# A change to a kernel

A Trainium2 kernel in raw Bass. Each change is traced through the code before it is run; then its result is given, and at the end why.

## The inputs

The reference program's inputs, by name, type and shape:

~~~text
x: float32 [256, 768]
src: int32 [4096]
dst: int32 [4096]
edge_type_3: int32 [4096]
L0_gnn_query_embs: float32 [8, 64, 768]
L0_gnn_W_rel1: float32 [3, 768, 768]
L0_gnn_W_root1: float32 [768, 768]
L0_gnn_b1: float32 [768]
L0_gnn_W_rel2: float32 [3, 768, 768]
L0_gnn_W_root2: float32 [768, 768]
L0_gnn_b2: float32 [768]
L0_gnn_Wg: float32 [768, 1536]
L0_gnn_bg: float32 [768]
L0_gnn_Wq: float32 [768, 1536]
L0_gnn_bq: float32 [768]
L0_ffn_Wr: float32 [768, 8]
L0_ffn_br: float32 [8]
L0_ffn_Wgu: float32 [8, 768, 1536]
L0_ffn_bgu: float32 [8, 1536]
L0_ffn_Wd: float32 [8, 768, 768]
L0_ffn_bd: float32 [8, 768]
L1_gnn_W1: float32 [1024, 768]
L1_gnn_att_src1: float32 [8, 128]
L1_gnn_att_dst1: float32 [8, 128]
L1_gnn_b1: float32 [1024]
L1_gnn_W2: float32 [768, 1024]
L1_gnn_att_src2: float32 [1, 768]
L1_gnn_att_dst2: float32 [1, 768]
L1_gnn_b2: float32 [768]
L1_ffn_norm1_w: float32 [768]
L1_ffn_Wq: float32 [768, 768]
L1_ffn_Wk: float32 [768, 768]
L1_ffn_Wv: float32 [768, 768]
L1_ffn_Wo: float32 [768, 768]
L1_ffn_norm2_w: float32 [768]
L1_ffn_gate_w: float32 [8, 768]
L1_ffn_Weg: float32 [8, 384, 768]
L1_ffn_Weu: float32 [8, 384, 768]
L1_ffn_Wed: float32 [8, 768, 384]
L1_ffn_Wsg: float32 [768, 768]
L1_ffn_Wsu: float32 [768, 768]
L1_ffn_Wsd: float32 [768, 768]
L2_gnn_W1: float32 [3, 768, 768]
L2_gnn_q1: float32 [768, 4]
L2_gnn_k1: float32 [768, 4]
L2_gnn_b1: float32 [768]
L2_gnn_W2: float32 [3, 768, 768]
L2_gnn_q2: float32 [768, 1]
L2_gnn_k2: float32 [768, 1]
L2_gnn_b2: float32 [768]
L2_ffn_gate_w: float32 [16, 768]
L2_ffn_shared_wg: float32 [2, 768, 384]
L2_ffn_shared_wu: float32 [2, 768, 384]
L2_ffn_shared_wd: float32 [2, 384, 768]
L2_ffn_wg: float32 [16, 768, 384]
L2_ffn_wu: float32 [16, 768, 384]
L2_ffn_wd: float32 [16, 384, 768]
L3_gnn_W: float32 [768, 768]
L3_gnn_b: float32 [768]
L3_ffn_phi: float32 [768, 64, 1]
L3_ffn_scale: float32 [1]
L3_ffn_w1: float32 [64, 768, 384]
L3_ffn_b1: float32 [64, 384]
L3_ffn_w2: float32 [64, 384, 768]
L3_ffn_b2: float32 [64, 768]
~~~

## The kernel

This version passes the check below. Parts that the changes do not touch are left out, as marked.

~~~python
from contextlib import ExitStack, contextmanager
import concourse.bass as bass
from concourse import mybir
F32 = mybir.dt.float32
F32R = mybir.dt.float32r
BF16 = mybir.dt.bfloat16
I32 = mybir.dt.int32
U32 = mybir.dt.uint32
ALU = mybir.AluOpType
ACT = mybir.ActivationFunctionType
AX_X = mybir.AxisListType.X
P = 128
N = 256
T = N // P
D = 768
K = D // P
# ... lines 17 to 40 left out
SMALL = {}
# ... lines 42 to 83 left out
def build(nc, x_in, edges, query, small_in, bias_in, bd_in, phi_in, slot_b1_in, slot_b2_in, stream, out):
    with ExitStack() as ctx:
# ... lines 86 to 97 left out
        rows = sb("rows", [P, T, D])
# ... lines 99 to 102 left out
        ident = sb("ident", [P, P])
# ... lines 104 to 213 left out
        psum = ctx.enter_context(nc.psum_tensor("psum", [P, 8, 512], F32))
# ... lines 215 to 225 left out
        root_asked, root_ready = sem("root_asked"), sem("root_ready")
# ... lines 227 to 260 left out
        phi_squared, phi_summed, phi_ready, slot_logits_done, soft_ready, soft_turned, soft_copied = (
            sem(n) for n in ("phi_squared", "phi_summed", "phi_ready", "slot_logits_done", "soft_ready",
                             "soft_turned", "soft_copied"))
# ... lines 264 to 290 left out
        flat_rows = rows[:].rearrange("p t d -> p (t d)")
# ... lines 292 to 301 left out
        def _(sp):
# ... lines 303 to 316 left out
        def _(pool):
            seen = Counts()
            pool.memset(ident[:], 0.0).then_inc(pool_wrote, 1)
            pool.wait_ge(pool_wrote, seen.upto(pool_wrote))
            pool.affine_select(out=ident[:], in_=ident[:], compare_op=ALU.not_equal, fill=1.0, base=0,
# ... lines 322 to 329 left out
                at, width = BIAS_AT[n], BIAS_ROWS[n]
                pool.dma_start(bias[:, 0:width], bias_in[:, at:at + width].broadcast_to([P, width]))\
                    .then_inc(bias_landed, 16)
            def sum_chunk(c, chunk):
                nodes = GROUP - BIASED
                by_node = flat_gate[:, bass.ds(c * GROUP + BIASED, nodes)].unsqueeze(2).broadcast_to([P, nodes, L])
                by_query = query_gate[:].rearrange("p k q -> p (k q)")[:, bass.ds(c * L, L)]\
                    .unsqueeze(1).broadcast_to([P, nodes, L])
                pool.tensor_tensor(chunk[:, BIASED:, :], by_node, by_query, ALU.add).then_inc(chunk_summed, 1)
            load_bias(0)
            pool.wait_ge(query_high_ready, seen.upto(query_high_ready))
            pool.tensor_tensor(query_low[:], query_cols[:], query_high[:].bitcast(F32), ALU.subtract)\
                .then_inc(query_split, 1)
            for layer in range(2):
                pool.wait_ge(gate_hidden_ready, seen.upto(gate_hidden_ready, 6 + 1 if layer == 0 else 1))
                chunk = [chunk_buffer(q, ALPHA_AT[layer]) for q in range(CHUNK_RING)]
                for c in range(CHUNK_RING):
                    if c == 2:
                        pool.wait_ge(gate_hidden_ready, seen.upto(gate_hidden_ready, 2))
                    sum_chunk(c, chunk[c])
                with seen.loop(pool, CHUNKS // CHUNK_RING - 1, {chunk_reduced: CHUNK_RING}) as i:
                    for s in range(CHUNK_RING):
                        pool.wait_ge(chunk_reduced, seen.upto(chunk_reduced))
                        sum_chunk(i * CHUNK_RING + (CHUNK_RING + s), chunk[s])
                seen.upto(chunk_reduced, CHUNK_RING)
                load_bias(layer + 1)
            pool.wait_ge(arena_free, seen.upto(arena_free))
            pool.dma_start(bd_rows[:], bd_in).then_inc(bd_landed, 16)
            for n in range(3, len(BIAS_ROWS)):
                load_bias(n)
            pool.wait_ge(arena_free, seen.upto(arena_free))
            pool.dma_start(phi[:], phi_in).then_inc(slots_landed, 16)
            pool.dma_start(slot_b1[:], slot_b1_in).then_inc(slots_landed, 16)
            pool.dma_start(slot_b2[:], slot_b2_in).then_inc(slots_landed, 16)
        @block.tensor
        def _(pe):
            seen = Counts()
            place = [0]
            def signal(what, n=1):
                pe.matmul(psum[0:2, 7, 508:510], tiny[:], tiny[:], start=True, stop=True).then_inc(what, n)
            def piece(turn=None, ahead=0):
                n = place[0] + ahead
                pe.wait_ge(ring_taken, n + 1 if turn is None else turn * RING + (n + 1))
                return high[n % RING], low[n % RING]
            def use(n=1):
                place[0] += n
            TERMS = ((0, 0), (0, 1), (1, 0))
            def product_rows(source, pieces, width, first=True, last=True, fresh=None):
                end = pieces[-1][1] - 1
                for k0, k1 in pieces:
                    weights = piece()
                    for k in range(k0, k1):
                        if fresh is not None and k % 2 == 0:
                            pe.wait_ge(fresh, seen.upto(fresh))
                        for t in range(T):
                            for n, (a, b) in enumerate(TERMS):
                                for j, c, size in row_parts(width):
                                    at = (k - k0) * width + c
                                    mm = pe.matmul(row_bank(t, j, size), source[a][:, k, node_tile(t)],
                                                   weights[b][:, at:at + size],
                                                   start=first and k == 0 and n == 0 and opens(t, j, size),
                                                   stop=last and k == end and n == 2, skip_group_check=True)
                    mm.then_inc(piece_used, 1)
                    use()
                if last:
                    signal(rows_done, 1)
            def product_cols(source, n, tile, done, fresh=None):
                for half in range(2):
                    weights = piece()
                    for f in range(3):
                        for k in range(K):
                            if fresh is not None and half == 0 and f == 0 and k % 2 == 0:
                                pe.wait_ge(fresh, seen.upto(fresh))
                            for m, (a, b) in enumerate(TERMS):
                                mm = pe.matmul(tile(3 * half + f),
                                               weights[b][:, k * HALF + f * P:k * HALF + (f + 1) * P],
                                               source[a][:, k, 0:n], start=k == 0 and m == 0,
                                               stop=k == K - 1 and m == 2)
                        if f == 2:
                            mm.then_inc(piece_used, 1)
                        if n == 512 or (3 * half + f) % 2 == 1:
                            signal(done)
# ... lines 412 to 417 stand in the diff
                        mm = pe.transpose(flat[:, k * N + t * P:k * N + (t + 1) * P],
                                          source[:, t, k * P:(k + 1) * P], ident[:])
                    if k % 2 == 1:
                        mm.then_inc(turned, 1)
            def await_cols(tiles=K):
                pe.wait_ge(cols_ready, seen.upto(cols_ready, tiles // 2))
            def turn_cols_back(source):
                for t in range(T):
                    for k in range(K):
                        at = t * D + k * P
                        mm = pe.transpose(flat[:, at:at + P], source[:, k, node_tile(t)], ident[:])
                        if (at + P) % 512 == 0:
                            mm.then_inc(turned_back, 1)
            pe.wait_ge(constants_ready, seen.upto(constants_ready, 3))
            pe.wait_ge(ones_ready, seen.upto(ones_ready))
            def count_edges():
                def tile(q, first, last):
                    pe.wait_ge(hot_ready, seen.upto(hot_ready))
                    for t in range(T):
                        for j, c, n in row_parts(REL * N):
                            mm = pe.matmul(row_bank(t, j, n), src_hot[q][:, node_tile(t)], key_hot[q][:, c:c + n],
                                           start=first and opens(t, j, n), stop=last, skip_group_check=True)
                    mm.then_inc(hot_used, 1)
                tile(0, True, False)
                tile(1, False, False)
                with seen.loop(pe, EDGE_TILES // 2 - 2, {hot_ready: 2}):
                    tile(0, False, False)
                    tile(1, False, False)
                tile(0, False, False)
                tile(1, False, True)
                signal(counted, 1)
                pe.wait_ge(raw_ready, seen.upto(raw_ready))
            def sum_counts():
                for j, c, n in row_parts(REL * N):
                    for t in range(T):
                        mm = pe.matmul(psum[:, 6 + j, 0:n], ones[:], raw_counts[:, t, c:c + n],
                                       start=t == 0, stop=t == T - 1)
                mm.then_inc(degree_done, 1)
                for t in range(T):
                    for r in range(REL):
                        for s in range(T):
                            at = t * REL * N + r * N + s * P
                            mm = pe.transpose(flat[:, at:at + P], raw_counts[:, s, r * N + t * P:r * N + (t + 1) * P],
                                              ident[:])
                mm.then_inc(counts_turned, 1)
            def l0_gnn():
                count_edges()
                pe.wait_ge(small_landed, seen.upto(small_landed, 16))
                pe.wait_ge(query_split, seen.upto(query_split))
                product_cols((query_high, query_low), B * L, lambda f: psum[:, f, 0:512], tile_done)
                pe.wait_ge(gate_hidden_ready, seen.upto(gate_hidden_ready, 6))
                sum_counts()
                pe.wait_ge(counts_ready, seen.upto(counts_ready))
                split_cols = (cols_high, cols_low)
                for layer in range(2):
                    assert place[0] == ROOT_AT[layer]
                    if layer == 0:
                        turn_rows(rows)
                        await_cols()
                    else:
                        pe.wait_ge(rows_back, seen.upto(rows_back, 3))
                    def aggregate_nodes(r):
                        for f in range(K):
                            for s in range(T):
                                mm = pe.matmul(col_tile(f), rows[:, s, f * P:(f + 1) * P],
                                               mean_counts[:, s, r * N:(r + 1) * N], start=s == 0, stop=s == T - 1)
                            if f % 2 == 1:
                                mm.then_inc(aggregated, 1)
                    halves = ((0, 3), (3, 6))
                    if layer == 1:
                        aggregate_nodes(0)
                    product_rows(split_cols, halves, D, last=False, fresh=cols_split)
                    if layer == 0:
                        pe.wait_ge(mean_counts_ready, seen.upto(mean_counts_ready))
                        aggregate_nodes(0)
                    for r in range(REL):
                        pe.wait_ge(aggregate_ready, seen.upto(aggregate_ready, 3))
                        if r + 1 < REL:
                            aggregate_nodes(r + 1)
                        product_rows((aggregate_high[r % 2], aggregate_low[r % 2]), halves, D, first=False,
                                     last=r == REL - 1)
                    turn_rows(rows)
# ... lines 500 to 503 left out
                    def fold(q):
                        pe.wait_ge(chunk_weighted, seen.upto(chunk_weighted))
                        for s in range(L // 16):
                            mm = pe.matmul(psum[:, q, 0:(GROUP - WHOLE) * 16]
                                           .rearrange("p (n l) -> p n l", n=GROUP - WHOLE), ident[:],
# ... lines 509 to 520 left out
                    for half in range(2):
                        for part, source in enumerate((split_cols, (attended_high, attended_low))):
                            weights = piece()
                            for f in range(3):
                                to = 3 * half + f
                                for k in range(K):
                                    if half == 0 and part == 1 and f == 0 and k % 2 == 0:
                                        pe.wait_ge(attended_split, seen.upto(attended_split))
                                    for m, (a, b) in enumerate(TERMS):
                                        opening = part == 0 and k == 0 and m == 0 and to not in (1, 5)
                                        mm = pe.matmul(col_tile(to),
                                                       weights[b][:, k * HALF + f * P:k * HALF + (f + 1) * P],
                                                       source[a][:, k, :], start=opening,
# ... lines 534 to 541 left out
            def experts(layer):
# ... lines 543 to 545 left out
                turn_rows(rows)
                await_cols()
                at, _ = SMALL[f"router{layer}"]
# ... lines 549 to 596 left out
                def add_biases():
                    pe.wait_ge(combine_ready, seen.upto(combine_ready))
                    for t in range(T):
                        mm = pe.transpose(psum[0:count, 7, t * P:(t + 1) * P], combine[:, t, 0:count], ident[:])
# ... lines 601 to 633 left out
            def edge_layer(n):
# ... lines 635 to 637 left out
                tiles = out_width // P
                source = (wide_high, wide_low) if n == 1 else (cols_high, cols_low)
                messages = message_rows(layer)
                turn_rows(wide_rows if n == 1 else rows, 8 if n == 1 else K)
                await_cols(8 if n == 1 else K)
                at, _ = SMALL[layer["att"]]
                for r in range(rel + 1):
                    if r > 0:
                        pe.wait_ge(rows_ready, seen.upto(rows_ready))
                    if r < rel:
                        product_rows(source, layer["pieces"], out_width, fresh=cols_split if r == 0 else None)
                    if r > 0:
                        turn_rows(messages[:, r - 1], tiles, awaited=True)
                        await_cols(tiles)
                        for t in range(T):
                            for k in range(tiles):
                                to = (t * rel + r - 1) * 16
                                mm = pe.matmul(psum[:, 7, to:to + 2 * heads], wide_cols[:, k, node_tile(t)],
                                               small[:, at + k * 2 * heads:at + (k + 1) * 2 * heads],
                                               start=k == 0, stop=k == tiles - 1)
# ... lines 658 to 660 left out
                for t in range(T):
                    mm = pe.transpose(psum[0:count, 7, t * P:(t + 1) * P], keys[:, t, 0:count], ident[:])
# ... lines 663 to 665 left out
                def pick_keys(i):
# ... lines 667 to 669 left out
                    for r in range(rel):
                        at = i % 2 * 1024 + r * N
                        row = r * heads + h
                        mm = pe.matmul(flat[:, at:at + N], ident[:, row:row + 1].broadcast_to([P, P]), key_rows[:],
                                       start=True, stop=True)
                    mm.then_inc(picked, 1)
                def turn_edges(i):
                    pe.wait_ge(edge_weighted, seen.upto(edge_weighted))
                    for m in range(rel * T):
                        at = 4 * 512 + m * P
                        mm = pe.transpose(flat[:, at:at + P], edge_exp[i % 2][:, m * P:(m + 1) * P], ident[:])
# ... lines 681 to 691 left out
                        for m in range(rel * T):
                            r, s = divmod(m, T)
                            mm = pe.matmul(psum[:, bank, 0:size], edge_turned[i % 2][:, m, :],
                                           messages[:, r, s, h * width + c:h * width + c + size],
                                           start=m == 0, stop=m == rel * T - 1)
                    mm.then_inc(mixed, 1)
                last = len(items)
                for s in range(last + 3):
                    if s < last:
                        pick_keys(s)
                    if 0 <= s - 3 < last:
                        mix(s - 3)
                    if 0 <= s - 2 < last:
                        turn_edges(s - 2)
                pe.wait_ge(lifted, seen.upto(lifted, 2))
                pe.wait_ge(stored, seen.upto(stored, 1 if width > 512 else 2))
            def self_attention():
                split_cols = (cols_high, cols_low)
                turn_rows(normed)
                await_cols()
                product_cols(split_cols, N, col_tile, tile_done, fresh=cols_split)
                pe.wait_ge(heads_ready, seen.upto(heads_ready, 3))
                product_cols(split_cols, N, col_tile, tile_done)
                product_rows(split_cols, ((0, 3), (3, 6)), D)
                pe.wait_ge(heads_ready, seen.upto(heads_ready, 3))
                pe.wait_ge(rows_ready, seen.upto(rows_ready))
                def scores(h):
                    if h >= 2:
                        pe.wait_ge(probs_exp, seen.upto(probs_exp))
                    for t in range(T):
                        mm = pe.matmul(psum[:, h % 2, t * N:(t + 1) * N], head_q[:, h // 2, node_tile(t)],
                                       head_k[h % 2][:, h // 2, :], start=True, stop=True)
                    mm.then_inc(scored, 1)
                def turn_probs(h):
                    pe.wait_ge(probs_ready, seen.upto(probs_ready))
                    for s in range(T):
                        for t in range(T):
                            mm = pe.transpose(psum[:, 2 + h % 2, s * N + t * P:s * N + (t + 1) * P],
                                              probs[h % 3][:, t, s * P:(s + 1) * P], ident[:])
                    mm.then_inc(probs_done, 1)
                def mix_values(h):
                    pe.wait_ge(probs_copied, seen.upto(probs_copied))
                    if h >= 2:
                        pe.wait_ge(context_ready, seen.upto(context_ready))
                    for s in range(T):
                        mm = pe.matmul(psum[:, 4 + h % 2, 0:N], values[:, s, h // 2 * P:(h // 2 + 1) * P],
                                       probs_turned[h % 2][:, s, :], start=s == 0, stop=s == T - 1)
                    mm.then_inc(context_done, 1)
                for s in range(HEADS + 3):
                    if s < HEADS:
                        scores(s)
                    if 0 <= s - 2 < HEADS:
                        turn_probs(s - 2)
                    if 0 <= s - 3 < HEADS:
                        mix_values(s - 3)
                pe.wait_ge(probs_exp, seen.upto(probs_exp, 2))
                pe.wait_ge(context_ready, seen.upto(context_ready, 2))
                product_rows((context_high, context_low), ((0, 3), (3, 6)), D, fresh=cols_split)
            def l1_gnn():
                edge_layer(0)
                edge_layer(1)
            def l1_ffn():
                self_attention()
                experts(1)
            def l2_gnn():
                edge_layer(2)
                edge_layer(3)
            def l3_gnn():
                turn_rows(rows)
                await_cols()
                product_rows((cols_high, cols_low), ((0, 3), (3, 6)), D, fresh=cols_split)
                pe.wait_ge(phi_squared, seen.upto(phi_squared))
                for k in range(K):
                    mm = pe.matmul(psum[:, 7, 0:SLOTS], ones[:], phi_squares[:, k, :], start=k == 0, stop=k == K - 1)
                mm.then_inc(phi_summed, 1)
                pe.wait_ge(rows_ready, seen.upto(rows_ready))
                for t in range(T):
                    for j, c, n in row_parts(D):
                        for s in range(T):
                            mm = pe.matmul(apart_bank(t, j, n), loop_counts[:, s, node_tile(t)], rows[:, s, c:c + n],
                                           start=s == 0, stop=s == T - 1)
                    mm.then_inc(rows_done, 1)
            def l3_ffn():
                turn_rows(rows)
                await_cols()
                pe.wait_ge(phi_ready, seen.upto(phi_ready))
                for t in range(T):
                    for k in range(K):
                        pe.matmul(psum[:, 3, t * SLOTS:(t + 1) * SLOTS], cols[:, k, node_tile(t)], phi[:, k, :],
                                  start=k == 0, stop=k == K - 1)
                for k in range(K):
                    mm = pe.matmul(psum[0:SLOTS, 4, 0:N], phi[:, k, :], cols[:, k, :], start=k == 0, stop=k == K - 1)
                mm.then_inc(slot_logits_done, 1)
                pe.wait_ge(soft_ready, seen.upto(soft_ready))
                for t in range(T):
                    pe.transpose(psum[0:SLOT_PAIR, 5, t * P:(t + 1) * P],
                                 mixing_pair[:, t].rearrange("p h n -> p (h n)"), ident[:])
                    mm = pe.transpose(psum[:, 6, t * SLOTS:(t + 1) * SLOTS], dispatch[:, node_tile(t)],
                                      ident[0:SLOTS, 0:SLOTS])
                mm.then_inc(soft_turned, 1)
                pe.wait_ge(soft_copied, seen.upto(soft_copied))
                for f in range(K):
                    for s in range(T):
                        mm = pe.matmul(psum[:, 7, f * SLOTS:(f + 1) * SLOTS], rows[:, s, f * P:(f + 1) * P],
                                       dispatch_rows[:, s, :], start=s == 0, stop=s == T - 1)
                mm.then_inc(slot_in_done, 1)
                def slot_products(tiles, width):
                    def one(q, first=False, last=False):
                        pe.wait_ge(mask_ready, seen.upto(mask_ready))
                        for k in range(tiles):
                            for weights in (high, low):
                                for j, c, n in row_parts(width):
                                    at = k * width + c
                                    mm = pe.matmul(psum[:, 3 + j, 0:n], slot_mask[q][:, k, :],
                                                   weights[q][:, at:at + n],
                                                   start=first and k == 0 and weights is high,
                                                   stop=last and k == tiles - 1 and weights is low)
                        mm.then_inc(piece_used, 1)
                    start = place[0]
                    one(start % RING, first=True)
                    with seen.loop(pe, (SLOTS - 4) // RING, {mask_ready: RING}):
                        for a in range(RING):
                            one((start + 1 + a) % RING)
                    for a in range(SLOTS - 3, SLOTS):
                        one((start + a) % RING, last=a == SLOTS - 1)
                    use(SLOTS)
                assert place[0] == SLOTS_AT and (SLOTS - 4) % RING == 0
                slot_products(K, SLOT_HIDDEN)
                signal(slot_sums_done, 1)
                pe.wait_ge(slot_sums_ready, seen.upto(slot_sums_ready))
                for k in range(3):
                    mm = pe.matmul(psum[:, 5, k * SLOTS:(k + 1) * SLOTS], slot_sum[:, k * P:(k + 1) * P],
                                   slot_fold[:], start=True, stop=True)
                mm.then_inc(slot_folded, 1)
                slot_products(3, D)
                signal(slot_out_done, 1)
                pe.wait_ge(slot_out_ready, seen.upto(slot_out_ready))
                for t in range(T):
                    for j, c, n in row_parts(D):
                        mm = pe.matmul(row_bank(t, j, n), mixing_cols[:, node_tile(t)], slot_out[:, c:c + n],
                                       start=opens(t, j, n), stop=True, skip_group_check=True)
                mm.then_inc(rows_done, 1)
            for stage in (l0_gnn, lambda: experts(0), l1_gnn, l1_ffn, l2_gnn, lambda: experts(2), l3_gnn,
                          l3_ffn)[:STOP]:
                stage()
        @block.scalar
        def _(act):
            seen = Counts()
            act.dma_start(edge_ints[:], edges).then_inc(edges_landed, 16)
            act.dma_start(small[:], small_in).then_inc(small_landed, 16)
            act.dma_start(query_cols[:], query).then_inc(query_landed, 16)
            act.wait_ge(small_landed, seen.upto(small_landed, 16))
            place = [0]
            def take_high(turn=None, ahead=0):
                n = place[0] + ahead
                slot, rounds = n % RING, n // RING + 1
                if n >= RING:
                    act.wait_ge(piece_used, n - RING + 1 if turn is None else turn * RING + (n - RING + 1))
                act.wait_ge(piece_landed[slot], 16 * rounds if turn is None else turn * 16 + 16 * rounds)
                for half in HALVES:
                    act.activation(high[slot][:, half], ring[slot][:, half], ACT.Copy).then_inc(high_ready, 1)
                if turn is None:
                    place[0] += 1
            def catch_up(at):
                while place[0] < at:
                    take_high()
            def take_root(n, p=P):
                act.wait_ge(root_asked, seen.upto(root_asked))
                act.activation(root[0:p, 0:n], root[0:p, 0:n], ACT.Sqrt).then_inc(root_ready, 1)
            def split_cols(source, to, b):
                act.activation(to[:, 2 * b:2 * b + 2, :], source[:, 2 * b:2 * b + 2, :], ACT.Copy)\
                    .then_inc(cols_high_ready, 1)
            def copy_turned(target, tiles=K, relu=False, scale=None, parts=None):
# ... lines 865 to 868 left out
                for b in range(tiles // 2):
# ... lines 870 to 882 left out
                if parts is not None:
                    split(tiles // 2 - 1, copied)
# ... lines 885 to 951 left out
            def experts(layer):
# ... lines 953 to 956 left out
                def squash_gate():
                    for last, tiles in ((0, slice(0, 2)), (1, slice(2, 3))):
                        to = squash[:, tiles, :].rearrange("p f n -> p (f n)")
                        if layer == 0:
                            act.wait_ge(gate_clipped, seen.upto(gate_clipped))
                            of = gate_part[:, tiles, :].rearrange("p f n -> p (f n)")
# ... lines 963 to 995 left out
            def edge_layer(n):
                layer = EDGE_LAYERS[n]
                rel, heads, width = layer["rel"], layer["heads"], layer["width"]
                tiles = heads * width // P
# ... lines 1000 to 1006 left out
                if rel == 1:
                    catch_up(EDGES_AT[n] + 6)
                    copy_turned(wide_cols, tiles)
                else:
                    for at in (7, 9, 9):
                        catch_up(EDGES_AT[n] + at)
                        copy_turned(wide_cols, tiles)
# ... lines 1014 to 1125 left out
        def _(dve):
# ... lines 1127 to 1141 left out
            def split_cols(source, parts, tiles=K):
                for b in range(tiles // 2):
                    two = slice(2 * b, 2 * b + 2)
                    dve.wait_ge(cols_high_ready, seen.upto(cols_high_ready))
                    dve.tensor_tensor(parts[1][:, two, :], source[:, two, :], parts[0][:, two, :].bitcast(F32),
# ... lines 1147 to 1177 left out
            def count_edges():
# ... lines 1179 to 1204 left out
                for t in range(T):
# ... lines 1206 to 1211 left out
                    dve.tensor_tensor(loop_counts[:, t, node_tile(t)], loop_counts[:, t, node_tile(t)], ident[:],
# ... lines 1213 to 1232 left out
            def l0_gnn():
# ... lines 1234 to 1241 left out
                layernorm(rows).then_inc(rows_ready, 1)
                copy_counts()
                for layer in range(2):
# ... lines 1245 to 1264 left out
                    for t in range(T):
                        for j, c, n in row_parts(D):
                            ins = dve.tensor_tensor(rows[:, t, c:c + n], row_bank(t, j, n), bias[:, c:c + n], ALU.add)
# ... lines 1268 to 1312 left out
                    for _ in range(3):
# ... lines 1314 to 1411 left out
            def experts(layer):
                if layer != 1:
                    layernorm(rows, first=1 if layer == 2 else 0).then_inc(vector_wrote, 1)
# ... lines 1415 to 1429 left out
                def activate(u):
# ... lines 1431 to 1444 left out
                    else:
                        for last, tiles in ((0, slice(0, 2)), (1, slice(2, 3))):
                            dve.wait_ge(squashed, seen.upto(squashed))
                            dve.wait_ge(up_done, seen.upto(up_done))
                            ins = dve.tensor_tensor(act_cols[:, tiles, :].rearrange("p f n -> p (f n)"),
                                                    squash[:, tiles, :].rearrange("p f n -> p (f n)"),
# ... lines 1451 to 1526 left out
            def edge_layer(n):
# ... lines 1528 to 1531 left out
                if n % 2 == 0:
                    layernorm(rows, first=1).then_inc(vector_wrote, 1)
# ... lines 1534 to 1585 left out
                target = (wide_rows, x, rows, x)[n]
# ... lines 1587 to 1639 left out
                elif n == 2:
                    dve.tensor_scalar(wide_rows[:, :, 0:D], rows[:], 0.0, None, ALU.min).then_inc(exp_asked, 1)
                    dve.tensor_scalar(rows[:], rows[:], 0.0, None, ALU.max).then_inc(vector_wrote, 1)
                    dve.wait_ge(vector_wrote, seen.upto(vector_wrote))
                    dve.wait_ge(exp_ready, seen.upto(exp_ready))
                    dve.scalar_tensor_tensor(rows[:], wide_rows[:, :, 0:D], -1.0, rows[:], ALU.add, ALU.add)\
# ... lines 1646 to 1648 left out
            def rms_rows(target, source):
                for t in range(T):
                    dve.tensor_tensor_reduce(normed[:, t, :], source[:, t, :], source[:, t, :], 1.0, 0.0,
# ... lines 1652 to 1658 left out
                for t in range(T):
                    dve.tensor_scalar(target[:, t, :], source[:, t, :], inverse[:, t:t + 1], None, ALU.mult)\
# ... lines 1661 to 1663 left out
            def self_attention():
                layernorm(rows, first=1).then_inc(vector_wrote, 1)
                dve.wait_ge(vector_wrote, seen.upto(vector_wrote))
                rms_rows(normed, rows)
# ... lines 1668 to 1671 left out
                dve.tensor_tensor(x[:], x[:], rows[:], ALU.add).then_inc(vector_wrote, 1)
# ... lines 1673 to 1715 left out
                for t in range(T):
                    for j, c, n in row_parts(D):
                        ins = dve.tensor_tensor(rows[:, t, c:c + n], rows[:, t, c:c + n], row_bank(t, j, n), ALU.add)
                ins.then_inc(vector_wrote, 1)
                dve.wait_ge(vector_wrote, seen.upto(vector_wrote))
                rms_rows(rows, rows)
# ... lines 1722 to 1735 left out
            def l3_gnn():
                layernorm(rows, first=1).then_inc(vector_wrote, 1)
# ... lines 1738 to 1753 left out
                for t in range(T):
                    for j, c, n in row_parts(D):
                        ins = dve.tensor_scalar(rows[:, t, c:c + n], row_bank(t, j, n), dinv[:, t:t + 1], None,
# ... lines 1757 to 1783 left out
            def l3_ffn():
                layernorm(rows, first=1).then_inc(vector_wrote, 1)
                dve.wait_ge(vector_wrote, seen.upto(vector_wrote))
                for t in range(T):
                    dve.tensor_tensor_reduce(squares[:], rows[:, t, :], rows[:, t, :], 1.0, 0.0, ALU.mult,
# ... lines 1789 to 1796 left out
                for t in range(T):
                    dve.tensor_scalar(rows[:, t, :], rows[:, t, :], inverse[:, t:t + 1], None, ALU.mult)\
# ... lines 1799 to 1840 left out
                dve.tensor_tensor(slot_fold[:], ident[:, 0:SLOTS], ident[:, SLOTS:SLOT_PAIR], ALU.add)
                def pair(source, tiles):
                    dve.tensor_copy(slot_pair[:, 0:tiles, 0:SLOTS], source[:]).then_inc(vector_wrote, 1)
                    dve.wait_ge(vector_wrote, seen.upto(vector_wrote))
                    dve.tensor_tensor(slot_pair[:, 0:tiles, SLOTS:SLOT_PAIR], source[:],
                                      slot_pair[:, 0:tiles, 0:SLOTS].bitcast(F32), ALU.subtract)\
                        .then_inc(vector_wrote, 1)
                    dve.wait_ge(vector_wrote, seen.upto(vector_wrote))
                def columns(of, slot, tiles=K):
                    return of[:, 0:tiles, :].rearrange("p k (h n) -> p (k h) n", h=2)[:, :, bass.ds(slot, 1)]
                def mask(slot, before, q, tiles):
                    if before is not None:
                        dve.tensor_copy(columns(slot_mask[q], before), slot_zero[:, 0:2 * K].unsqueeze(2))
                    dve.tensor_copy(columns(slot_mask[q], slot, tiles), columns(slot_pair, slot, tiles))\
                        .then_inc(mask_ready, 1)
                rounds, rest = divmod(SLOTS - 3, RING)
                def slots(tiles):
                    first = place[0]
                    with dve.Fori(0, rounds) as i:
                        for a in range(RING):
                            take_low(i, a)
                            mask(i * RING + (3 + a), i * RING + a, (first + a) % RING, tiles)
                    place[0] += rounds * RING
                    for n in range(SLOTS - rest, SLOTS):
                        q = place[0] % RING
                        take_low()
                        mask(n, n - 3, q, tiles)
# ... lines 1868 to 1914 left out
    for unit, after in zip(units, units[1:]):
# ... lines 1916 to 1956 left out
def _small(a, np):
# ... lines 1958 to 1978 left out
    assert all(parts[n].shape == (P, width) for n, (_, width) in SMALL.items())
    return np.concatenate([parts[n] for n in SMALL], axis=1)
def kernel(**inputs):
# ... lines 1982 to 1992 left out
    rows = [a[n] for n in ("L0_gnn_b1", "L0_gnn_b2", "L1_gnn_b1", "L1_gnn_b2", "L2_gnn_b1", "L2_gnn_b2", "L3_gnn_b")]
    arrays = {
        "x_in": a["x"], "edges": edges, "query": query, "small_in": _small(a, np),
        "bias_in": np.concatenate(rows)[None], "bd_in": a["L0_ffn_bd"],
# ... lines 1997 to 2008 left out
~~~

## The check

Each version is built for the chip and then run in the instruction-level simulator with its race detector on. The run must end, and the outputs must be finite and agree with the reference within bounds. A version can fail by a data race, a semaphore race, a deadlock, NaN or inf, wrong values, a read of memory that it has not written, or a refusal by the build. The simulator fills memory that was never written with NaN and refuses most reads of bytes that still belong to an earlier tile.

## Change 1, to the kernel above

~~~diff
--- before.py
+++ after.py
@@ -412,6 +412,8 @@
                     use()
             def turn_rows(source, tiles=K, awaited=False):
                 if not awaited:
+                    for _ in range(36):
+                        pe.matmul(psum[0:2, 7, 384:508], ident[:, 0:2], ident[:, 0:124], start=True, stop=True)
                     pe.wait_ge(rows_ready, seen.upto(rows_ready))
                 for k in range(tiles):
                     for t in range(T):
~~~

### Trace

1. The single hunk, in `turn_rows`, adds 36 matmuls on the TensorE queue when `awaited` is false, ahead of the `rows_ready` wait. Each reads `ident[:, 0:2]` (stationary) and `ident[:, 0:124]` (moving) and writes `psum[0:2, 7, 384:508]`: bank 7, quadrant 0. No semaphore is incremented or waited.

2. Operand legality. `ident` is F32 `[128, 128]`, so the contraction covers 128 partitions, the output is 2 partitions by 124 columns, and 384+124 = 508. The bytes are 1536 to 2032 of a 2048-byte bank. Output is fp32 in PSUM, at most 512 columns. `signal` starts at column 508, so bytes do not overlap it. Legal.

3. Is `ident` written before the first read? `pool.memset(ident[:], 0.0)`, then `affine_select`, precede the PE's `pe.wait_ge(constants_ready, seen.upto(constants_ready, 3))`. The select's own increment is left out, but existing transposes read the same `ident` behind the same wait. `counts_turned` transposes already come before the first `turn_rows`. No unwritten read appears.

4. Counts: `seen.upto(rows_ready)` is called once per unawaited turn, as before. No increment is added, so no wait changes its value. No deadlock follows.

5. Does `start=True` harm an open accumulation group? The Trainium skill's PSUM page says it clears the written bits of the whole 2 KiB bank on the touched quadrant. Bank 7 groups visible before a turn are closed: the degree sums stop at `t == T - 1`, edge logits at `k == tiles - 1`, phi sums at `k == K - 1`. Data stays, so values in columns below 384 survive. No wrong sum appears.

6. The bank question is different: can ScalarE or VectorE be accessing bank 7 while these matmuls write it? The old turn wrote only `flat[:, k * N + t * P...]`, at most columns 0..1535 for six tiles and 0..2047 for eight, banks 0 to 3, and after `rows_ready`. The new writes touch bank 7 before that wait. The PSUM page states that two engines on one bank and quadrant collide even at disjoint columns.

7. First trip, `l0_gnn` layer 0. `sum_counts` writes `psum[:, 6 + j, 0:n]`, so bank 7 may hold degrees. PE then waits `counts_ready`. Whether that increment follows the degree read is in left-out lines; `mean_counts_ready` is waited only after the root product. This place stays open.

8. Middle trips. In `edge_layer`, bank 7 holds logits and key transposes; these feed `key_rows`, and the layer ends with `lifted` and `stored` waits before the next turn. `experts` uses bank 7 for `combine`, consumed inside that stage. The waits around these are partly left out; no visible line leaves such a reader open.

9. Last trip, `l3_ffn`. In `l3_gnn` PE writes `psum[:, 7, 0:SLOTS]` from `ones` and `phi_squares`, then `mm.then_inc(phi_summed, 1)`. A reader must take those sums out of bank 7, quadrant 0 included, to make the normalised phi. PE continues with `pe.wait_ge(rows_ready, ...)`, the `apart_bank` matmuls and `rows_done`, and enters `l3_ffn`, whose first call is `turn_rows(rows)`.

10. What orders that read before the new writes? PE's wait for the phi result is `pe.wait_ge(phi_ready, seen.upto(phi_ready))`, placed after `turn_rows(rows)` and `await_cols()`. Formerly the next bank 7 write was the slot input product, behind `phi_ready` and `soft_copied`. Now 36 writes precede even the second `rows_ready`. Only the earlier `rows_ready`, the one before the `apart_bank` products, could cover the read, and only if VectorE drains the sums before that increment.

11. That `rows_ready` releases PE from work on `rows` alone, and the phi chain has its own semaphore. The reading lines are among 1738 to 1753, 1757 to 1783 or later, left out. If the sums are read after `rows_ready` is incremented, nothing holds PE back: the `apart_bank` matmuls do not wait for phi, and the 36 matmuls follow directly. The printed waits provide no explicit phi edge there.

12. Ranking: the likeliest fault is an unordered bank 7 access, with the phi sums against the new writes in `l3_ffn` the strongest site and the degree sums in `l0_gnn` an earlier possible one. Data, counts and shapes otherwise hold. The forecast is a PSUM bank conflict reported as a data race; the left-out reader lines leave some room for a pass.

Verdict before the run: it fails with a data race (chance of passing: 30 in 100).

### Result

The version failed with a data race.

~~~text
PsumBankConflict: PSUM bank conflict (core 0): DVE READ(psum) and the earlier PE WRITE(psum) both use PSUM bank 7, partitions 0-31, and nothing orders them: the earlier instruction is PE instruction #10693 and engine DVE is only synchronized with PE instructions through #10684.
Prior Instruction I-6591 :  PE Matmult out=[dt.float32@psum_set+3968:[[4096, 2], [1, 124]]] in=[dt.float32@ident_set:[[128, 128], [1, 124]], dt.float32@ident_set:[[128, 128], [1, 2]]] start_tensor_calc=True stop_tensor_calc=True tile_size=(128, 32) tile_position=(0, 0) 
Current Instruction I-11200 : DVE TensorCopy wait:S[phi_summed]>=1 out=[dt.float32@root_set:[[64, 128], [1, 64]]] in=[dt.float32@psum_set+3584:[[4096, 128], [1, 64]]]  update:S[root_asked]++1
~~~

## Trying a fix

Steps 9 to 11 found it: the phi_summed copy into root at psum_set+3584 (I-11200) meets PE's 124-column write, #10693, while DVE knows PE only through #10684. PE's existing phi_ready wait must precede l3_ffn's added matmuls; this keeps them ahead of the rows_ready wait.

~~~diff
--- before.py
+++ after.py
@@ -775,7 +775,7 @@
                     mm.then_inc(rows_done, 1)
             def l3_ffn():
+                pe.wait_ge(phi_ready, seen.upto(phi_ready))
                 turn_rows(rows)
                 await_cols()
-                pe.wait_ge(phi_ready, seen.upto(phi_ready))
                 for t in range(T):
                     for k in range(K):
~~~

The normalised phi depends on the copied sums, so phi_ready should order that read before the writes. Its count is unchanged. The risk is a deadlock if its left-out increment follows work that needs the last turn; the copy precedes DVE's wait for the second rows_done, so the chain likely finishes first. The run passed the earlier turns without a report, and this is the last unawaited one. A pass is expected. Chance of passing: 88 in 100.

The patched version passed the check.

The run confirms that waiting for `phi_ready` first removes the reported conflict without a deadlock; the patched version was not run on a chip. The patch cures the fault and keeps all 36 matmuls, but in `l3_ffn` they cannot now overlap the phi chain. The cause's "must precede" is too strong: omitting them at this call would also do. The forecast's "the copy precedes DVE's wait" is inferred about left-out lines. The increment of `phi_ready` also stands in left-out lines; that it follows the copy is borne out by the pass.

## Why change 1 failed

The deciding rule is in the Trainium skill's PSUM page: two engines collide by bank and quadrant, disjoint columns included. What protected the copy before the change was the order of PE's own work: its next bank 7 write, the slot input product, follows `phi_ready` and `soft_copied`. If the two accesses overlap in time on a chip, that page gives `PSUM_COLLISION`, status 1004 and mostly wrong reads (not run).

The trace in hindsight. The forecast before the run was right, and by the real cause. Steps 9 to 11 decided it and hold. Step 11 left open when the sums are read, those lines being left out; the message settles that nothing orders the copy with the added write. Step 7's degree sums and step 8's sites stayed open on left-out lines. The patched version still issues the 36 matmuls at those turns and passed, so in the simulator they are no fault.

To carry over. When filler matmuls are put ahead of a wait in a shared helper, check at every call site whether another engine may still read or write that PSUM bank and quadrant, and whether an earlier PE wait covers that access; unused columns do not separate two engines.
